# A change to a kernel

A Trainium2 kernel in raw Bass. Each change is traced through the code before it is run; then its result is given, and at the end why.

## The inputs

From the reference program:

~~~python
kernel_name = 'mk_xattn_seq_d2_seqx_r8_3dee25'
~~~

The reference program's inputs, by name, type and shape:

~~~text
x: float32 [2, 512, 128]
ctx_1024: float32 [2, 77, 128]
L0_xattn_ln1_g: float32 [128]
L0_xattn_ln1_b: float32 [128]
L0_xattn_ln2_g: float32 [128]
L0_xattn_ln2_b: float32 [128]
L0_xattn_ln3_g: float32 [128]
L0_xattn_ln3_b: float32 [128]
L0_xattn_a1_wq: float32 [128, 128]
L0_xattn_a1_wk: float32 [128, 128]
L0_xattn_a1_wv: float32 [128, 128]
L0_xattn_a1_wo: float32 [128, 128]
L0_xattn_a1_bo: float32 [128]
L0_xattn_a2_wq: float32 [128, 128]
L0_xattn_a2_wk: float32 [128, 128]
L0_xattn_a2_wv: float32 [128, 128]
L0_xattn_a2_wo: float32 [128, 128]
L0_xattn_a2_bo: float32 [128]
L0_xattn_ff_w1: float32 [128, 1024]
L0_xattn_ff_b1: float32 [1024]
L0_xattn_ff_w2: float32 [512, 128]
L0_xattn_ff_b2: float32 [128]
L0_xattn_d_q1: float32 [1]
L0_xattn_d_k1: float32 [1]
L0_xattn_d_v1: float32 [1]
L0_xattn_d_w1: float32 [1]
L0_xattn_d_q2: float32 [1]
L0_xattn_d_k2: float32 [1]
L0_xattn_d_v2: float32 [1]
L0_xattn_d_w2: float32 [1]
L1_xattn_W_qkv: float32 [128, 384]
L1_xattn_W_self_out: float32 [128, 128]
L1_xattn_W_q: float32 [128, 128]
L1_xattn_W_kv: float32 [128, 256]
L1_xattn_W_cross_out: float32 [128, 128]
L1_xattn_W1: float32 [128, 512]
L1_xattn_b1: float32 [512]
L1_xattn_W2: float32 [512, 128]
L1_xattn_b2: float32 [128]
L1_xattn_ln1_scale: float32 [128]
L1_xattn_ln1_bias: float32 [128]
L1_xattn_ln2_scale: float32 [128]
L1_xattn_ln2_bias: float32 [128]
L1_xattn_ln3_scale: float32 [128]
L1_xattn_ln3_bias: float32 [128]
~~~

## The kernel

This version passes the check below. Parts that the changes do not touch are left out, as marked.

~~~python
import struct
from contextlib import ExitStack
import concourse.bass as bass
from concourse import mybir
F32 = mybir.dt.float32
BF16 = mybir.dt.bfloat16
FP16 = mybir.dt.float16
ALU = mybir.AluOpType
ACT = mybir.ActivationFunctionType
AX = mybir.AxisListType
P = 128
B, N, M = 2, 512, 77
H, DH = 16, 8
# ... lines 14 to 16 left out
NC = F2 // P
# ... lines 18 to 20 left out
RND = 1.5 * 2.0 ** 23
H16 = 1024.0
BIG = 1.0e30
PARTS = 3
# ... lines 25 to 27 left out
G4 = 4
# ... lines 29 to 31 left out
AHEAD = 5
# ... lines 33 to 35 left out
GH = 4
# ... lines 37 to 44 left out
SQUARE = ["L0_xattn_a1_wq", "L0_xattn_a1_wk", "L0_xattn_a1_wv", "L0_xattn_a1_wo",
# ... lines 46 to 48 left out
def build(nc, ins, out):
    ctx = ExitStack()
    with ctx:
        def sb(name, shape, dt=F32):
            return ctx.enter_context(nc.sbuf_tensor(name, shape, dt))
        def sem(name):
            return ctx.enter_context(nc.semaphore(name))
# ... lines 56 to 63 left out
        ident = sb("ident", [P, P])
# ... lines 65 to 68 left out
        headmask = sb("headmask", [P, H])
# ... lines 70 to 74 left out
        rscal = sb("rscal", [P, 8])
        lgs = sb("lgs", [P, 2])
# ... lines 77 to 79 left out
        wsq = {n: sb("w_" + n, [P, P]) for n in SQUARE}
# ... lines 81 to 85 left out
        w1 = sb("w1", [P, F2])
        w2 = sb("w2", [P, NC, P])
        ctx_tok = sb("ctx_tok", [M, B, P])
        ctxT = sb("ctxT", [P, B * M])
        qt = sb("qt", [P, N])
# ... lines 91 to 107 stand in the diff
        otok = sb("otok", [P, B, N])
        oT = xhat[:].rearrange("p n d -> p (n d)")
        k2T = sb("k2T", [P, B * M], BF16)
        k2bd = sb("k2bd", [P, B, G4, M], BF16)
        v2i = sb("v2i", [M, B, P], BF16)
        kT1 = sb("kT1", [P, B * M])
        k1bd = sb("k1bd", [P, B, G4, M])
        v1x = sb("v1x", [M, B * H * VE + 32])
        xs, xp0, xp1, xn0, xn1 = (arena[:, k * H * M:(k + 1) * H * M].rearrange("p (h m) -> p h m", h=H)
# ... lines 117 to 126 left out
        qp, kp = ([t[:, (3 * w) * N // 2:(3 * w + 3) * N // 2].bitcast(BF16).rearrange("p (t n) -> p t n", t=PARTS)
                   for t in (share[:], arena[:, 0:3 * N])] for w in range(2))
# ... lines 129 to 131 left out
        nm = sb("nm", [P, B, NB * H])
        nm_r = sb("nm_r", [P, 2, NB * H])
        nmp = sb("nmp", [P, NB, PARTS, H], BF16)
        nmT = sb("nmT", [PARTS * H, N], BF16)
        pt1 = arena[:].rearrange("p (r g n) -> p r g n", r=2, g=GH)
# ... lines 137 to 142 stand in the diff
        ld = {n: sem("ld_" + n) for n in ["x0", "x1", "ln1", "rows", "scal", "w_a1", "w_ctx", "w_a2", "wo", "ctx",
                                          "bias", "ff", "l1a", "l1b"]}
        k_ident, k_head, k_rest, k_ids = (sem("k_" + n) for n in ["ident", "head", "rest", "ids"])
        consts_dve = sem("consts_dve")
        cols_ps = sem("cols_ps")
        cols_all = sem("cols_all")
        ln_chain, ln_var, ln_rstd, ln_xhat, ln_T, ln_out = (sem("ln_" + n) for n in
                                                            ["chain", "var", "rstd", "xhat", "T", "out"])
# ... lines 151 to 159 stand in the diff
        ctx_T = sem("ctx_T")
        ctx_Ts = sem("ctx_Ts")
        x_scores, x_max, x_sub, x_exp, x_chain, x_norm, x_16, x_T, x_evac, x_pv = (sem("x_" + n) for n in
            ["scores", "max", "sub", "exp", "chain", "norm", "16", "T", "evac", "pv"])
        y_scores, y_max, y_sub, y_exp, y_T, y_evac, y_pv, y_ox, y_oT, y_rec, y_norm = (sem("y_" + n) for n in
            ["scores", "max", "sub", "exp", "T", "evac", "pv", "ox", "oT", "rec", "norm"])
        f_mm, f_act, f_mul, f_out, g_mm, g_act, g_out = (sem("f_" + n) for n in
            ["mm", "act", "mul", "out", "mm1", "act1", "out1"])
        s_hi, s_r, s_mid, s_lo, s_v, s_ones, y_q, s_w = (sem("s_" + n) for n in
            ["hi", "r", "mid", "lo", "v", "ones", "yq", "w"])
        k_ones = sem("k_ones")
        k_head4 = sem("k_head4")
        s_scr, k_scr = ([sem(n + str(b)) for b in range(B)] for n in ["s_scr", "k_scr"])
        s_stk = {n + str(b): sem("s_stk_" + n + str(b)) for n in "qk" for b in range(B)}
        m_scores, m_max, m_chain, m_parts, m_T, m_Ts, m_scr, m_row = (sem("m_" + n) for n in
            ["scores", "max", "chain", "parts", "T", "Ts", "scr", "row"])
        p_scores, p_exp, p_pv, p_ox, p_T, p_rec, p_norm = (sem("p_" + n) for n in
            ["scores", "exp", "pv", "ox", "T", "rec", "norm"])
        stored = sem("stored")
# ... lines 179 to 181 left out
        def feat(b):
            return slice(N * b, N * b + N)
# ... lines 184 to 196 left out
        def _(sp):
# ... lines 198 to 200 left out
            sp.dma_start(x[:, tok(0), :], xv[:, tok(0), :]).then_inc(ld["x0"], 16)
            for r in range(2):
                row(LN_NAMES[r], r).then_inc(ld["ln1"], 16)
            sp.dma_start(x[:, tok(1), :], xv[:, tok(1), :]).then_inc(ld["x1"], 16)
            for n in ["L0_xattn_a1_wq", "L0_xattn_a1_wk", "L0_xattn_a1_wv"]:
                sp.dma_start(wsq[n][:], ins[n]).then_inc(ld["w_a1"], 16)
            sp.dma_start(ctx_tok[:], ins["ctx_1024"].rearrange("b m d -> m b d")).then_inc(ld["ctx"], 16)
            for n in ["L0_xattn_a2_wk", "L0_xattn_a2_wv"]:
                sp.dma_start(wsq[n][:], ins[n]).then_inc(ld["w_ctx"], 16)
            sp.dma_start(wkv[:], ins["L1_xattn_W_kv"]).then_inc(ld["w_ctx"], 16)
            for r in range(2, len(LN_NAMES)):
                row(LN_NAMES[r], r).then_inc(ld["rows"], 16)
            sp.dma_start(vrows[COL_B1_0:COL_B1_1, :], ins["L0_xattn_ff_b1"].rearrange("(a n) -> a n", n=P))\
                .then_inc(ld["rows"], 16)
            sp.dma_start(vrows[COL_B1_1:VROWS, :], ins["L1_xattn_b1"].rearrange("(a n) -> a n", n=P))\
                .then_inc(ld["rows"], 16)
            for n in BIASES:
                sp.dma_start(bias_bc[n][:], ins[n].partition_broadcast(P)).then_inc(ld["bias"], 16)
            for n in ["L0_xattn_a1_wo", "L0_xattn_a2_wo"]:
                sp.dma_start(wsq[n][:], ins[n]).then_inc(ld["wo"], 16)
            sp.dma_start(wsq["L0_xattn_a2_wq"][:], ins["L0_xattn_a2_wq"]).then_inc(ld["w_a2"], 16)
            sp.dma_start(ffw1[:], ins["L0_xattn_ff_w1"]).then_inc(ld["ff"], 16)
            sp.dma_start(ffw2[:], ins["L0_xattn_ff_w2"].rearrange("(c p) n -> p c n", p=P)).then_inc(ld["ff"], 16)
            sp.dma_start(wqkv[:], ins["L1_xattn_W_qkv"]).then_inc(ld["l1a"], 16)
            for n in ["L1_xattn_W_self_out", "L1_xattn_W_q", "L1_xattn_W_cross_out"]:
                sp.dma_start(wsq[n][:], ins[n]).then_inc(ld["l1a"], 16)
# ... lines 227 to 232 stand in the diff
                sp.dma_start(scr_k[b, 0:PARTS].rearrange("t p n -> p t n"), kp[b]).then_inc(k_scr[b], 16)
                sp.dma_start(scr_k[b, PARTS:].rearrange("t p n -> p t n"), kp[b][:, 0:PARTS - 1, :])\
                    .then_inc(k_scr[b], 16)
                sp.wait_ge(s_scr[b], 16)
                for u in range(PARTS):
                    at = PARTS * u * DH
                    sp.dma_start(q_st[at:at + PARTS * DH, b * H * N:(b + 1) * H * N],
                                 scr_q[b].rearrange("t (d h) n -> (t d) (h n)", d=DH)).then_inc(s_stk["q%d" % b], 16)
                sp.wait_ge(k_scr[b], 32)
                sp.wait_ge(a_pv, 2 * B * H)
                for u in range(PARTS):
                    at = PARTS * u * DH
                    sp.dma_start(k_st[at:at + PARTS * DH, b * H * N:(b + 1) * H * N],
                                 scr_k[b, u:u + PARTS].rearrange("t (d h) n -> (t d) (h n)", d=DH))\
                        .then_inc(s_stk["k%d" % b], 16)
            sp.wait_ge(k_ones, 1)
            sp.dma_start(k_st[DATA:ROWS, :].rearrange("t (h n) -> t h n", n=N),
                         ones_k[:].unsqueeze(1).to_broadcast([PARTS, B * H, N])).then_inc(s_ones, 16)
            for b in range(B):
                sp.wait_ge(m_Ts, b + 1)
                sp.dma_start(scr_m[b], nmT[:]).then_inc(m_scr, 16)
                sp.wait_ge(m_scr, 16 * (b + 1))
                sp.dma_start(q_st[DATA:ROWS, b * H * N:(b + 1) * H * N].rearrange("t (h n) -> t h n", h=H),
                             scr_m[b].rearrange("(t h) n -> t h n", t=PARTS)).then_inc(m_row, 16)
            for b in range(B):
                sp.wait_ge(res_ready, 5 * B + b + 1)
                sp.dma_start(out[b].rearrange("(n p) d -> p n d", p=P), x[:, tok(b), :]).then_inc(stored, 16)
            sp.wait_ge(stored, 16 * B)
        @block.gpsimd
        def _(pool):
            pool.memset(ident[:], 0.0).then_inc(k_ident, 1)
            pool.memset(neghalf[:], -0.5).then_inc(k_ident, 1)
            pool.memset(ones_row[:], 1.0).then_inc(k_ident, 1)
# ... lines 266 to 271 stand in the diff
                               pattern=[[-DH, H]], channel_multiplier=1).then_inc(k_head, 1)
            pool.wait_ge(k_head, 2)
            pool.affine_select(out=headmask[:], in_=headmask[:], compare_op=ALU.is_ge, fill=0.0, base=DH - 1,
                               pattern=[[DH, H]], channel_multiplier=-1).then_inc(k_head, 1)
            def rstd_of(g):
                b = g % B
                pool.wait_ge(ln_var, g + 1)
# ... lines 279 to 295 stand in the diff
            rstd_of(1)
            pool.memset(v1x[:], 1.0).then_inc(k_rest, 1)
            def l1_constants():
                pool.memset(mask_qk[:], 0.0).then_inc(k_rest, 1)
                pool.memset(mask_kq[:], 0.0).then_inc(k_rest, 1)
# ... lines 301 to 307 left out
            def block_diagonal(src, dst):
                for b in range(B):
                    pool.tensor_tensor(dst[:, b], src[:, b * M:(b + 1) * M].unsqueeze(1).to_broadcast([P, G4, M]),
                                       headmask4[:].unsqueeze(2).to_broadcast([P, G4, M]), ALU.mult).then_inc(c_bd, 1)
            for i in range(2):
                for j in range(2):
                    quantise(i, i, j)
            def quantise_heads(first, last):
                with pool.Fori(first, last) as k:
                    for r in range(2):
                        for j in range(2):
                            quantise(2 * k + r, r, j)
            quantise_heads(1, 8)
            pool.wait_ge(k_head4, 1)
            pool.wait_ge(q_int, 7)
            block_diagonal(k2T, k2bd)
# ... lines 324 to 332 stand in the diff
                if not (isinstance(v, int) and v < 2):
                    pool.wait_ge(x_16, v - 1)
                pool.nop(nofuse=True)
                pool.tensor_tensor(xnr[r], xpr[r], xrec[:, r, :].unsqueeze(2).to_broadcast([P, H, M]), ALU.mult)\
                    .then_inc(x_norm, 1)
# ... lines 338 to 340 left out
            with pool.Fori(1, NB) as k:
# ... lines 342 to 346 left out
            pool.wait_ge(q_int, 10)
            pool.tensor_copy(wqk.rearrange("p (w d h) -> p w d h", w=2, d=DH),
                             wqkv[:, 0:2 * P].rearrange("p (w h d) -> p w d h", w=2, d=DH)).then_inc(s_w, 1)
# ... lines 350 to 356 left out
        def _(act):
            for k, n in enumerate(SCALARS):
                act.dma_start(scal_row[0:1, k:k + 1], ins[n].rearrange("(a n) -> a n", a=1)).then_inc(ld["scal"], 16)
            def norm_out(g):
                s, b = g // B, g % B
                act.wait_ge(ln_T, g + 1)
                if g == 0:
                    act.wait_ge(consts_dve, 1)
                nc.scalar.activation(nT[:, feat(b)], ps[:, glue_banks(s, b)[0], :], ACT.Identity,
                                     bias=cols[:, 2 * s + 1:2 * s + 2], scale=cols[:, 2 * s:2 * s + 1])\
                    .then_inc(ln_out, 1)
            def out_T(g):
                b = g % B
                bank = glue_banks(after_attention(g), b)[0]
                act.wait_ge(o_T, g + 1)
                nc.scalar.activation(oT[:, feat(b)], ps[:, bank, :], ACT.Copy).then_inc(o_Ts, 1)
            def integers(n, dst, rows=P, width=N):
                act.wait_ge(qclip, n)
                nc.scalar.activation(dst, qt2[0:rows, 0:width], ACT.Copy, bias=-RND).then_inc(q_int, 1)
            act.wait_ge(k_ident, 4)
# ... lines 377 to 389 stand in the diff
                nc.scalar.activation(ctxT[:], ps[:, 7, 0:B * M], ACT.Copy).then_inc(ctx_Ts, 1)
            def kv1_copies():
                act.wait_ge(cols_all, 1)
                nc.scalar.activation(cols[:, 2:VROWS], ps[:, 7, 162:160 + VROWS], ACT.Copy).then_inc(c_kv1, 1)
                nc.scalar.activation(kT1[:], ps[:, 7, 0:B * M], ACT.Copy).then_inc(c_kv1, 1)
                act.wait_ge(k_rest, 1)
# ... lines 396 to 441 stand in the diff
                    act.wait_ge(x_norm, v - 1)
                nc.scalar.activation(xpr[r], xs, ACT.Exp, scale=lgs[:, 1:2]).then_inc(x_exp, 1)
            def cross_16(v, r):
                act.wait_ge(x_norm, v + 1)
                if not (isinstance(v, int) and v == 0):
                    act.wait_ge(x_T, v)
                nc.scalar.activation(x16[:], xnr[r], ACT.Copy, bias=H16).then_inc(x_16, 1)
# ... lines 449 to 467 left out
            for b in range(B):
                for c in range(NC):
# ... lines 470 to 473 left out
                    nc.scalar.activation(gact[:, c % 2, :], ps[:, 4 * b + 2 * (c % 2), :], ACT.Gelu,
                                         bias=cols[:, COL_B1_0 + NC + c:COL_B1_0 + NC + c + 1]).then_inc(f_act, 1)
                if b == 0:
                    norm_out(5)
            for b in range(B):
                norm_out(6 + b)
                for w, dst in enumerate([qp[b], kp[b]]):
                    act.wait_ge(proj_done, 8 + 3 * b + w + 1)
                    nc.scalar.activation(dst[:, 0, :], ps[:, 4 * b + 1 + w, :], ACT.Copy).then_inc(s_hi, 1)
                for w, dst in enumerate([qp[b], kp[b]]):
                    act.wait_ge(s_r, 2 * b + w + 1)
                    nc.scalar.activation(dst[:, 1, :], res[:, w, :], ACT.Copy).then_inc(s_mid, 1)
# ... lines 486 to 570 left out
            def relu(b):
                for c in range(NC):
                    act.wait_ge(g_mm, NC * b + c + 1)
                    nc.scalar.activation(gg[:, c, feat(b)], ps[:, 4 * b + c, :], ACT.Relu,
                                         bias=cols[:, COL_B1_1 + c:COL_B1_1 + c + 1]).then_inc(g_act, 1)
# ... lines 576 to 580 left out
        def _(pe):
            mm = nc.tensor.matmul
# ... lines 583 to 589 left out
            def project(b, bank, w):
                return mm(ps[:, bank, :], w, nT[:, feat(b)], start=True, stop=True)
# ... lines 592 to 596 left out
            def out_T(g):
                b = g % B
                bank = glue_banks(after_attention(g), b)[0]
# ... lines 600 to 605 left out
                for n in range(NB):
                    t = pe.transpose(ps[:, bank, n * P:(n + 1) * P], otok[:, b, n * P:(n + 1) * P], ident[:])
                t.then_inc(o_T, 1)
            def out_proj(g, w):
                b = g % B
                bank = glue_banks(after_attention(g), b)[1]
                pe.wait_ge(o_Ts, g + 1)
                for n in range(NB):
                    t = mm(ps[:, bank, n * P:(n + 1) * P], oT[:, N * b + n * P:N * b + (n + 1) * P], w,
                           start=True, stop=True)
                t.then_inc(o_wo, 1)
            pe.wait_ge(k_ident, 4)
            pe.wait_ge(ld["ln1"], 32)
            pe.transpose(ps[:, 5, 0:2], vrows[0:2, :], ident[0:2, 0:2]).then_inc(cols_ps, 1)
            norm_T(0)
            pe.wait_ge(ld["scal"], 16 * 8)
# ... lines 622 to 649 stand in the diff
                    for b in range(B):
# ... lines 651 to 657 stand in the diff
                    mm(ps[:, 7, 0:B * M], wkv[:, 0:P], ctxT[:], start=True, stop=True)
                    for b in range(B):
                        t = mm(ps[0:M, 7, 256 + b * P:256 + (b + 1) * P], ctxT[:, b * M:(b + 1) * M],
                               wkv[:, P:2 * P], start=True, stop=True)
# ... lines 662 to 686 stand in the diff
                        at = (q * NB + k) * P
                        t = pe.transpose(bank16(4 + j)[:, at:at + P], p16[:, i % 2, j, q, k * P:(k + 1) * P],
                                         ident16[:])
                t.then_inc(a_T, 1)
            def pv(u):
                i, j = u // 2, u % 2
                b, h = i // H, i % H
                pe.wait_ge(a_evac, u + 1)
                for q in range(2):
                    for k in range(NB):
                        at = (2 * j + q) * P + h * DH
                        w = (NB * b + k) * P + h * DH
# ... lines 699 to 706 stand in the diff
                project(b, glue_banks(1, b)[1], wsq["L0_xattn_a2_wq"][:]).then_inc(proj_done, 1)
            def cross_scores(v):
                if v:
                    pe.wait_ge(x_sub, v)
                for k in range(4):
                    rows = slice(32 * k, 32 * k + 32)
                    t = mm(ps[:, k, 0:GH * M], qi[rows, v * P:(v + 1) * P], k2bd[rows, v // NB], start=True, stop=True)
# ... lines 714 to 721 left out
            def cross_pv(v):
                pe.wait_ge(x_evac, v + 1)
                for h in range(H):
                    at = (v % NB) * P + h * DH
                    t = mm(ps[:, 6 + v // NB, at:at + DH], xpT[:, h * P:(h + 1) * P],
# ... lines 727 to 754 stand in the diff
                    cross_scores(0)
            out_T(1)
            pe.wait_ge(a_evac, UNITS)
            for v in range(1, B * NB + 3):
                if v == NB:
                    pe.wait_ge(q_int, 10)
                if v == 1:
                    out_proj(1, wsq["L0_xattn_a1_wo"][:])
# ... lines 763 to 817 left out
            def max_scores(i, blocks):
                for q in blocks:
                    n = (q + 1) * P
                    bank, ring = (q, NB) if i < H + AHEAD else (q % 2, 2)
# ... lines 822 to 825 left out
                    mm(ps[:, bank, q * P:n], identb[:], mask_qk[:], start=False, stop=True).then_inc(m_scores, 1)
# ... lines 827 to 832 left out
            def project_q(b):
                pe.wait_ge(ln_out, 8 + b + 1)
                project(b, glue_banks(4, b)[1], wsq["L1_xattn_W_q"][:]).then_inc(proj_done, 1)
            def scores_T(i, blocks):
                for k in blocks:
# ... lines 838 to 840 left out
                    bank, at = [(2, 0), (3, 0), (4, 0), (3, N - P)][k]
# ... lines 842 to 846 left out
            def pv1(group, blocks):
                b, r = group // GH, group % 2
                for k in blocks:
# ... lines 850 to 853 left out
                    for g in range(GH):
                        w = (NB * b + k) * H * VE + ((group % GH) * GH + g) * VE
                        t = mm(ps[32 * g:32 * g + 32, 5 + r, k * P:N], v1[:, w:w + 32],
# ... lines 857 to 860 left out
            def out_T1(group):
                pe.wait_ge(p_ox, group + 1)
                if group:
                    pe.wait_ge(p_norm, group)
                for q in range(NB):
                    t = pe.transpose(ps[:, 7, q * P:(q + 1) * P], ox[:, q * P:(q + 1) * P], ident[:])
# ... lines 867 to 873 stand in the diff
            pe.wait_ge(k_rest, 6)
            pe.wait_ge(s_stk["q0"], 16 * PARTS)
            pe.wait_ge(s_stk["k0"], 16 * PARTS)
            for i in range(H):
                max_scores(i, range(NB))
                keep_busy(FILL)
            shift_T(0)
            pe.wait_ge(s_stk["q1"], 16 * PARTS)
            pe.wait_ge(s_stk["k1"], 16 * PARTS)
# ... lines 883 to 916 left out
            def cross1_scores(v):
                if v:
                    pe.wait_ge(y_sub, v)
                for k in range(4):
                    rows = slice(32 * k, 32 * k + 32)
# ... lines 922 to 995 left out
        def _(dve):
            quantisations = [0]
            ts, tt = nc.vector.tensor_scalar, nc.vector.tensor_tensor
            sv = scal[:].rearrange("p (l k) -> p k l", l=2)
            def constants():
# ... lines 1001 to 1004 left out
                nc.vector.scalar_tensor_tensor(out=lgs[:], in0=sv[:, 0, :], scalar=SCALE, in1=sv[:, 1, :],
                                               op0=ALU.mult, op1=ALU.mult).then_inc(consts_dve, 1)
                tt(ods[:], sv[:, 2, :], sv[:, 3, :], ALU.mult).then_inc(consts_dve, 1)
                dve.wait_ge(consts_dve, 5)
            def norm_stats(g, eps):
# ... lines 1010 to 1022 left out
                ts(vareps[:, tok(b)], mv[:, tok(b), 1], eps, None, ALU.add).then_inc(ln_var, 1)
# ... lines 1024 to 1030 left out
            def quantise(src, r, rows, n):
                if quantisations[0]:
                    dve.wait_ge(qclip, quantisations[0])
                ts(qt[0:rows, 0:n], src, r, RND, ALU.mult, ALU.add).then_inc(qchain, 1)
                dve.wait_ge(qchain, quantisations[0] + 1)
                if quantisations[0]:
                    dve.wait_ge(q_int, quantisations[0])
                ts(qt2[0:rows, 0:n], qt[0:rows, 0:n], RND - 128.0, RND + 127.0, ALU.max, ALU.min).then_inc(qclip, 1)
                quantisations[0] += 1
            def residual(b, bank_view):
                return tt(x[:, tok(b), :], bank_view, x[:, tok(b), :], ALU.add).then_inc(res_ready, 1)
            def add_bias(b, name, norms, count):
                dve.wait_ge(ln_xhat, norms)
                bc = bias_bc[name][:].unsqueeze(1).to_broadcast([P, NB, P])
                tt(x[:, tok(b), :], x[:, tok(b), :], bc, ALU.add).then_inc(bias_in, 1)
                dve.wait_ge(bias_in, count)
            norm_stats(0, EPS0)
            dve.wait_ge(cols_ps, 1)
            nc.vector.tensor_copy(cols[:, 0:2], ps[:, 5, 0:2]).then_inc(consts_dve, 1)
            norm_apply(0)
# ... lines 1051 to 1079 stand in the diff
                dve.wait_ge(a_exp, 4 * i + 2 * j + 2)
                if not (isinstance(i, int) and i == 0):
                    dve.wait_ge(a_scaled, 2 * i + j - 1)
                nc.vector.reciprocal(rsum[:, j, :], psums[:, j, :]).then_inc(a_rec, 1)
            def evacuate(i, j):
                dve.wait_ge(a_T, 2 * i + j + 1)
# ... lines 1086 to 1125 stand in the diff
                    step(i)
            def output0(b, stage):
                ts(otok[:, b, :], ps[:, 6 + b, :], ods[:, stage:stage + 1], None, ALU.mult).then_inc(o_tok, 1)
# ... lines 1129 to 1151 stand in the diff
            def bc(t):
                return t[:].rearrange("p (k h) -> p k h", k=4).unsqueeze(3).to_broadcast([P, 4, 4, M])
            def shifted(v, scores_sem, max_sem, exp_sem, sub_sem):
                dve.wait_ge(scores_sem, v + 1)
                nc.vector.tensor_reduce(xmax[:].rearrange("p (k h) -> p k h", k=4), s_view, AX.X, ALU.max)\
                    .then_inc(max_sem, 1)
                dve.wait_ge(max_sem, v + 1)
                if not (isinstance(v, int) and v == 0):
                    dve.wait_ge(exp_sem, v)
                tt(heads4(xs), s_view, bc(xmax), ALU.subtract).then_inc(sub_sem, 1)
            def cross_rec(v, r):
# ... lines 1163 to 1165 left out
                ts(xtmp[:], xsum[:], scal[:, 7:8], None, ALU.mult).then_inc(x_chain, 1)
# ... lines 1167 to 1170 left out
            def cross_evac(v):
# ... lines 1172 to 1174 left out
                ts(xpT.rearrange("m (k n) -> m k n", k=2), ps[0:M, 4:6, :].bitcast(FP16), H16, 255.0,
                   ALU.subtract, ALU.min).then_inc(x_evac, 1)
# ... lines 1177 to 1181 left out
            dve.wait_ge(a_pv, 2 * B * H)
# ... lines 1183 to 1256 left out
            def shift_parts(b):
                src = nm[:, b].rearrange("p (q h) -> p q h", q=NB)
# ... lines 1259 to 1271 left out
            def group_out(group, b):
# ... lines 1273 to 1275 left out
                dst = otok[:, b, :].rearrange("p (q r) -> p q r", q=NB)
                at = (group - b * GH) * GH * DH
# ... lines 1278 to 1354 left out
~~~

## The check

Each version is built for the chip and then run in the instruction-level simulator with its race detector on. The run must end, and the outputs must be finite and agree with the reference within bounds. A version can fail by a data race, a semaphore race, a deadlock, NaN or inf, wrong values, a read of memory that it has not written, or a refusal by the build. The simulator fills memory that was never written with NaN and refuses most reads of bytes that still belong to an earlier tile.

## Change 1, to the kernel above

~~~diff
--- before.py
+++ after.py
@@ -91,17 +91,21 @@
         qt2 = sb("qt2", [P, N])
         wqk = qt2[:, 0:2 * P]
         qi = sb("qi", [P, B * N], BF16)
-        ki = sb("ki", [P, B * N], BF16)
         vi = sb("vi", [P, B * NB * P], BF16)
         q_st = sb("q_st", [ROWS, B * H * N], BF16)
         k_st = sb("k_st", [P, B * H * N], BF16)
+        q4, k4 = (k_st[:, w * B * G4 * N:(w + 1) * B * G4 * N].rearrange("p (b t n) -> p b t n", b=B, t=G4)
+                  for w in range(2))
+        kparts = k_st[:, 2 * B * G4 * N:2 * B * G4 * N + B * PARTS * N].rearrange("p (b t n) -> p b t n", b=B, t=PARTS)
+        place_q = sb("place_q", [32, P], BF16)
+        place_k = sb("place_k", [32, P + PARTS * DH], BF16)
         arena = sb("arena", [P, 2 * GH * HW])
-        pexp = arena[:, 0:4 * N].rearrange("p (j q n) -> p j q n", j=2, q=2)
+        pexp = arena[:, 0:8 * N].rearrange("p (r j q n) -> p r j q n", r=2, j=2, q=2)
+        kscaled = arena[:, 8 * N:9 * N]
         psums = sb("psums", [P, 2, 2])
         rsum = sb("rsum", [P, 2, 2])
         prec = sb("prec", [P, 2, 2])
         nmax = sb("nmax", [P, 2, 2])
-        nbias = sb("nbias", [P, 2, 2])
         share = sb("share", [P, 6 * N])
         p16 = share[:, 0:4 * N].bitcast(FP16).rearrange("p (r j q n) -> p r j q n", r=2, j=2, q=2)
         pT = share[:, 4 * N:6 * N].bitcast(BF16).rearrange("p (j q k n) -> p j q k n", j=2, q=2, k=NB)
@@ -137,6 +141,7 @@
         gact = sb("gact", [P, 2, N])
         gg = arena[:, GH * HW:GH * HW + NC * B * N].rearrange("p (c n) -> p c n", c=NC)
         ps = ctx.enter_context(nc.psum_tensor("ps", [P, 8, N], F32))
+        scr_i = nc.dram_tensor("scr_i", [B, 1 + PARTS, P, N], BF16, kind="Internal").ap()
         scr_q = nc.dram_tensor("scr_q", [B, PARTS, P, N], BF16, kind="Internal").ap()
         scr_k = nc.dram_tensor("scr_k", [B, 2 * PARTS - 1, P, N], BF16, kind="Internal").ap()
         scr_m = nc.dram_tensor("scr_m", [B, PARTS * H, N], BF16, kind="Internal").ap()
@@ -151,9 +156,11 @@
         res_ready = sem("res_ready")
         proj_done = sem("proj_done")
         qchain, qclip, q_int = (sem(n) for n in ["qchain", "qclip", "q_int"])
-        a_mask, a_mask_hi, a_mask1 = sem("a_mask"), sem("a_mask_hi"), sem("a_mask1")
-        a_scores, a_max, a_bias, a_exp, a_rec, a_scaled, a_quant, a_T, a_evac, a_pv = (sem("a_" + n) for n in
-            ["scores", "max", "bias", "exp", "rec", "scaled", "quant", "T", "evac", "pv"])
+        i_hi, i_r, i_mid, i_lo, i_place, i_ps, i_q0, i_k0 = (sem("i_" + n) for n in
+            ["hi", "r", "mid", "lo", "place", "ps", "q0", "k0"])
+        i_scr, i_stk = ([sem(n + str(b)) for b in range(B)] for n in ["i_scr", "i_stk"])
+        a_scores, a_max, a_exp, a_rec, a_scaled, a_quant, a_T, a_evac, a_pv = (sem("a_" + n) for n in
+            ["scores", "max", "exp", "rec", "scaled", "quant", "T", "evac", "pv"])
         o_tok, o_T, o_Ts, o_wo = (sem("o_" + n) for n in ["tok", "T", "Ts", "wo"])
         c_ready, c_kv1, c_bd = (sem("c_" + n) for n in ["ready", "kv1", "bd"])
         bias_in = sem("bias_in")
@@ -227,6 +234,20 @@
             sp.dma_start(w1[:], ins["L1_xattn_W1"]).then_inc(ld["l1b"], 16)
             sp.dma_start(w2[:], ins["L1_xattn_W2"].rearrange("(c p) n -> p c n", p=P)).then_inc(ld["l1b"], 16)
             for b in range(B):
+                first = 1 - b
+                sp.wait_ge(q_int, [2, 5][b])
+                sp.dma_start(scr_i[b, 0], qi[:, feat(b)]).then_inc(i_scr[b], 16)
+                sp.wait_ge(i_lo, b + 1)
+                sp.dma_start(scr_i[b, 1:].rearrange("t p n -> p t n"), kparts[:, b]).then_inc(i_scr[b], 16)
+                sp.wait_ge(i_scr[b], 32)
+                for g in range(G4):
+                    for p in range(PARTS):
+                        at = 32 * g + DH * p
+                        for dst, src in ((q4, 0), (k4, 1 + p)):
+                            sp.dma_start(dst[at:at + DH, b, first:, :],
+                                         scr_i[b, src].rearrange("(t g d) n -> g d t n", t=G4, g=G4)[g, :, first:, :])\
+                                .then_inc(i_stk[b], 16)
+            for b in range(B):
                 sp.wait_ge(s_lo, 2 * b + 1)
                 sp.dma_start(scr_q[b].rearrange("t p n -> p t n"), qp[b]).then_inc(s_scr[b], 16)
                 sp.wait_ge(s_lo, 2 * b + 2)
@@ -266,6 +287,16 @@
             pool.wait_ge(k_ident, 3)
             pool.affine_select(out=ident[:], in_=ident[:], compare_op=ALU.not_equal, fill=1.0, base=0,
                                pattern=[[-1, P]], channel_multiplier=1).then_inc(k_ident, 1)
+            pool.memset(place_q[:], 0.0).then_inc(i_place, 1)
+            pool.memset(place_k[:], 0.0).then_inc(i_place, 1)
+            pool.wait_ge(i_place, 2)
+            pool.wait_ge(k_ident, 4)
+            corner = ident[0:32, 0:32].rearrange("r (g d) -> r g d", g=G4)
+            for p in range(PARTS):
+                pool.tensor_copy(place_q[:].rearrange("r (g c) -> r g c", g=G4)[:, :, DH * p:DH * p + DH], corner)\
+                    .then_inc(i_place, 1)
+            pool.tensor_copy(place_k[:, PARTS * DH:].rearrange("r (g c) -> r g c", g=G4)[:, :, 0:DH], corner)\
+                .then_inc(i_place, 1)
             pool.memset(headmask[:], 1.0).then_inc(k_head, 1)
             pool.wait_ge(k_head, 1)
             pool.affine_select(out=headmask[:], in_=headmask[:], compare_op=ALU.is_ge, fill=0.0, base=0,
@@ -279,17 +310,12 @@
                 pool.tensor_tensor(rstd[:, tok(b)], vareps[:, tok(b)], neghalf[:], ALU.pow).then_inc(ln_rstd, 1)
             def quantise(i, r, j):
                 u = 2 * i + j
-                pool.wait_ge(a_rec, u + 1)
-                if not (isinstance(i, int) and i < 1):
-                    pool.wait_ge(a_quant, u - 1)
-                pool.nop(nofuse=True)
-                pool.tensor_scalar(prec[:, j, :], rsum[:, j, :], rscal[:, 3:4], None, ALU.mult).then_inc(a_scaled, 1)
                 pool.wait_ge(a_scaled, u + 1)
                 if not (isinstance(i, int) and i < 2):
                     pool.wait_ge(a_T, u - 3)
                 pool.nop(nofuse=True)
                 for q in range(2):
-                    w = pool.tensor_scalar(p16[:, r, j, q, :], pexp[:, j, q, :], prec[:, j, q:q + 1], H16,
+                    w = pool.tensor_scalar(p16[:, r, j, q, :], pexp[:, r, j, q, :], prec[:, j, q:q + 1], H16,
                                            ALU.mult, ALU.add)
                 w.then_inc(a_quant, 1)
             rstd_of(0)
@@ -324,9 +350,9 @@
             quantise_heads(8, 9)
             pool.wait_ge(c_kv1, 3)
             block_diagonal(kT1, k1bd)
-            quantise_heads(9, 11)
+            quantise_heads(9, 12)
             rstd_of(2)
-            quantise_heads(11, B * H // 2)
+            quantise_heads(12, B * H // 2)
             l1_constants()
             def normalise(v, r):
                 pool.wait_ge(x_chain, 3 * v + 3)
@@ -377,13 +403,18 @@
             nc.scalar.activation(ident16[:], ident[:], ACT.Copy).then_inc(k_ids, 1)
             nc.scalar.activation(identb[:], ident[:], ACT.Copy).then_inc(k_ids, 1)
             norm_out(0)
-            integers(1, qi[:, feat(0)])
-            integers(2, ki[:, feat(0)])
-            act.wait_ge(k_head, 3)
-            act.wait_ge(q_int, 2)
-            for h in range(2):
-                nc.scalar.activation(k_st[:, h * N:(h + 1) * N], ki[:, feat(0)], ACT.Copy,
-                                     scale=headmask[:, h:h + 1]).then_inc(a_mask, 1)
+            def key_part(n, b):
+                if n == 0:
+                    act.wait_ge(q_int, 3 * b + 1)
+                    nc.scalar.activation(kparts[:, b, 0, :], kscaled, ACT.Copy).then_inc(i_hi, 1)
+                else:
+                    act.wait_ge(i_r, b + 1)
+                    nc.scalar.activation(kparts[:, b, 1, :], kscaled, ACT.Copy).then_inc(i_mid, 1)
+            key_part(0, 0)
+            integers(2, qi[:, feat(0)])
+            key_part(1, 0)
+            act.wait_ge(i_ps, 1)
+            nc.scalar.activation(q4[:, 0, 0, :], ps[:, 4, :], ACT.Copy).then_inc(i_q0, 1)
             integers(3, vi[:, feat(0)])
             def context_copy():
                 act.wait_ge(ctx_T, 1)
@@ -396,46 +427,57 @@
                 nc.scalar.activation(v1x[:, 0:B * H * VE].rearrange("m (r e) -> m r e", e=VE)[:, :, 0:DH],
                                      ps[0:M, 7, 256:512].rearrange("m (r e) -> m r e", e=DH), ACT.Copy)\
                     .then_inc(c_kv1, 1)
-            def exps(i, j):
+            def scaled(i, j):
+                u = 2 * i + j
+                act.wait_ge(a_rec, u + 1)
+                if not (isinstance(i, int) and i < 1):
+                    act.wait_ge(a_quant, u - 1)
+                nc.scalar.activation(prec[:, j, :], rsum[:, j, :], ACT.Copy, scale=rscal[:, 3:4]).then_inc(a_scaled, 1)
+            def exps(i, r, j):
                 u = 2 * i + j
                 act.wait_ge(a_max, u + 1)
-                nc.scalar.activation(nbias[:, j, :], nmax[:, j, :], ACT.Copy, scale=lgs[:, 0:1]).then_inc(a_bias, 1)
-                act.wait_ge(a_bias, u + 1)
+                if not (isinstance(i, int) and i < 2):
+                    act.wait_ge(a_quant, u - 3)
+                for q in range(2):
+                    nc.scalar.activation(pexp[:, r, j, q, :], ps[:, 2 * j + q, :], ACT.Exp, bias=nmax[:, j, q:q + 1],
+                                         accum_out=psums[:, j, q:q + 1]).then_inc(a_exp, 1)
+            def exp_head(i, r):
+                exps(i, r, 0)
                 if not (isinstance(i, int) and i == 0):
-                    act.wait_ge(a_quant, u - 1)
-                for q in range(2):
-                    nc.scalar.activation(pexp[:, j, q, :], ps[:, 2 * j + q, :], ACT.Exp,
-                                         bias=nbias[:, j, q:q + 1], scale=lgs[:, 0:1],
-                                         accum_out=psums[:, j, q:q + 1]).then_inc(a_exp, 1)
+                    scaled(i - 1, 1)
+                exps(i, r, 1)
+                scaled(i, 0)
             def exp_scores(first, last):
-                with act.Fori(first, last) as i:
-                    for j in range(2):
-                        exps(i, j)
-            for i in range(15):
-                for j in range(2):
-                    exps(i, j)
+                with act.Fori(first, last) as k:
+                    for r in range(2):
+                        exp_head(2 * k + r, r)
+            for i in range(H):
+                exp_head(i, i % 2)
                 if i == 1:
                     norm_out(1)
                 if i == 4:
-                    integers(4, qi[:, feat(1)])
+                    key_part(0, 1)
                 if i == 6:
-                    integers(5, ki[:, feat(1)])
-                if i == 8:
+                    key_part(1, 1)
+                if i == 7:
+                    integers(5, qi[:, feat(1)])
+                if i == 9:
                     integers(6, vi[:, feat(1)])
-                if i == 9:
+                if i == 10:
                     context_copy()
-                if i == 11:
+                if i == 13:
                     integers(7, k2T[:], width=B * M)
                     integers(8, v2i[:].rearrange("m b n -> m (b n)"), rows=M, width=B * P)
-                if i == 14:
+                if i == 15:
                     kv1_copies()
-            exp_scores(15, 20)
+            exp_scores(8, 11)
             out_T(0)
-            exp_scores(20, 26)
+            exp_scores(11, 14)
             norm_out(2)
-            exp_scores(26, 28)
+            exp_scores(14, 15)
             integers(9, qi[:, feat(0)])
-            exp_scores(28, B * H)
+            exp_scores(15, 16)
+            scaled(B * H - 1, 1)
             def cross_exp(v, r):
                 act.wait_ge(x_sub, v + 1)
                 if not (isinstance(v, int) and v < 2):
@@ -622,28 +664,28 @@
             mm(ps[:, 6, 0:8], ones_row[:], scal_row[:], start=True, stop=True).then_inc(cols_ps, 1)
             pe.wait_ge(ld["w_a1"], 48)
             pe.wait_ge(ln_out, 1)
-            project(0, 1, wsq["L0_xattn_a1_wq"][:]).then_inc(proj_done, 1)
-            project(0, 2, wsq["L0_xattn_a1_wk"][:]).then_inc(proj_done, 1)
+            project(0, 1, wsq["L0_xattn_a1_wk"][:]).then_inc(proj_done, 1)
+            project(0, 2, wsq["L0_xattn_a1_wq"][:]).then_inc(proj_done, 1)
             project_tok(0, 3, wsq["L0_xattn_a1_wv"][:]).then_inc(proj_done, 1)
             def prepare(u):
                 if u == 2:
                     norm_T(1)
                 if u == 6:
                     pe.wait_ge(ln_out, 2)
-                    project(1, 7, wsq["L0_xattn_a1_wq"][:]).then_inc(proj_done, 1)
+                    project(1, 7, wsq["L0_xattn_a1_wk"][:]).then_inc(proj_done, 1)
                 if u == 10:
                     pe.wait_ge(qchain, 4)
-                    project(1, 7, wsq["L0_xattn_a1_wk"][:]).then_inc(proj_done, 1)
+                    project(1, 7, wsq["L0_xattn_a1_wq"][:]).then_inc(proj_done, 1)
                 if u == 14:
                     pe.wait_ge(qchain, 5)
                     project_tok(1, 7, wsq["L0_xattn_a1_wv"][:]).then_inc(proj_done, 1)
-                if u == 18:
+                if u == 19:
                     pe.wait_ge(qchain, 6)
                     pe.wait_ge(ld["ctx"], 16)
                     for b in range(B):
                         t = pe.transpose(ps[:, 7, M * b:M * b + M], ctx_tok[:, b, :], ident[0:M, 0:M])
                     t.then_inc(ctx_T, 1)
-                if u == 22:
+                if u == 23:
                     pe.wait_ge(ld["w_ctx"], 48)
                     pe.wait_ge(ctx_Ts, 1)
                     mm(ps[:, 7, 0:B * M], wsq["L0_xattn_a2_wk"][:], ctxT[:], start=True, stop=True)
@@ -651,7 +693,7 @@
                         t = mm(ps[0:M, 7, 256 + b * P:256 + (b + 1) * P], ctxT[:, b * M:(b + 1) * M],
                                wsq["L0_xattn_a2_wv"][:], start=True, stop=True)
                     t.then_inc(c_ready, 1)
-                if u == 27:
+                if u == 28:
                     pe.wait_ge(qchain, 8)
                     pe.wait_ge(ld["rows"], 16 * len(LN_NAMES))
                     pe.transpose(ps[:, 7, 160:160 + VROWS], vrows[:], ident[0:VROWS, 0:VROWS])
@@ -662,25 +704,25 @@
                     t.then_inc(cols_all, 1)
             def scores(u):
                 i, j = u // 2, u % 2
-                b = i // H
-                if i < 2:
-                    pe.wait_ge(a_mask, i + 1)
-                elif i < H:
-                    pe.wait_ge(a_mask_hi, i - 1)
-                else:
-                    pe.wait_ge(a_mask1, i - H + 1)
+                b, h = i // H, i % H
+                t, g = h // G4, h % G4
+                if u == 2 * G4:
+                    pe.wait_ge(i_stk[0], 2 * 16 * G4 * PARTS)
+                elif u == 2 * H:
+                    pe.wait_ge(i_stk[1], 2 * 16 * G4 * PARTS)
+                rows = slice(32 * g, 32 * g + PARTS * DH)
                 for q in range(2):
                     if u >= 2:
                         pe.wait_ge(a_exp, 2 * u + q - 3)
-                    at = b * N + (2 * j + q) * P
-                    mm(ps[:, 2 * j + q, :], qi[:, at:at + P], k_st[:, i * N:(i + 1) * N],
+                    at = (2 * j + q) * P
+                    mm(ps[:, 2 * j + q, :], q4[rows, b, t, at:at + P], k4[rows, b, t, :],
                        start=True, stop=True).then_inc(a_scores, 1)
             def transposes(u):
                 i, j = u // 2, u % 2
                 if u >= 2:
                     pe.wait_ge(a_evac, u - 1)
                 for _ in range(FILL_UNIT):
-                    mm(ps[:, 4 + j, :], ki[:, 0:P], ki[:, feat(0)], start=True, stop=True)
+                    mm(ps[:, 4 + j, :], vi[:, 0:P], vi[:, feat(0)], start=True, stop=True)
                 pe.wait_ge(a_quant, u + 1)
                 for q in range(2):
                     for k in range(NB):
@@ -699,8 +741,18 @@
                         t = mm(ps[:, 6 + b, at:at + DH], pT[:, j, q, k, :], vi[:, w:w + DH],
                                start=(k == 0), stop=(k == NB - 1))
                 t.then_inc(a_pv, 1)
+            pe.wait_ge(i_place, 6)
             pe.wait_ge(q_int, 2)
+            pe.wait_ge(consts_dve, 1)
+            mm(ps[:, 4, :], place_q[:], qi[0:32, feat(0)], start=True, stop=True).then_inc(i_ps, 1)
+            pe.wait_ge(i_lo, 1)
+            for p in range(PARTS):
+                t = mm(ps[:, 5, :], place_k[:, DH * (PARTS - p):DH * (PARTS - p) + P], kparts[0:32, 0, p, :],
+                       start=(p == 0), stop=(p == PARTS - 1))
+            t.then_inc(i_ps, 1)
             pe.wait_ge(k_ids, 2)
+            pe.wait_ge(i_q0, 1)
+            pe.wait_ge(i_k0, 1)
             def project_q0(b):
                 pe.wait_ge(ld["w_a2"], 16)
                 pe.wait_ge(ln_out, 2 + b + 1)
@@ -727,28 +779,28 @@
                            v2i[:, v // NB, h * DH:(h + 1) * DH], start=True, stop=True)
                 t.then_inc(x_pv, 1)
             UNITS = 2 * B * H
-            for u in range(UNITS + 4):
+            for u in range(UNITS + 5):
                 if u == 1:
                     pe.wait_ge(q_int, 3)
                 if u < UNITS:
                     scores(u)
-                if 3 <= u < UNITS + 3:
-                    transposes(u - 3)
-                if u == 36:
+                if 4 <= u < UNITS + 4:
+                    transposes(u - 4)
+                if u == 37:
                     pe.wait_ge(c_kv1, 3)
-                if u >= 4:
-                    pv(u - 4)
+                if u >= 5:
+                    pv(u - 5)
                 prepare(u)
-                if u == 38:
+                if u == 40:
                     pe.wait_ge(ld["wo"], 32)
                     out_T(0)
-                if u == 40:
+                if u == 45:
                     out_proj(0, wsq["L0_xattn_a1_wo"][:])
-                if u == 49:
+                if u == 52:
                     norm_T(2)
-                if u == 53:
+                if u == 58:
                     project_q0(0)
-                if u == UNITS + 2:
+                if u == UNITS + 3:
                     pe.wait_ge(a_exp, 2 * UNITS)
                     pe.wait_ge(c_bd, 2)
                     pe.wait_ge(q_int, 9)
@@ -867,7 +919,7 @@
                 t.then_inc(p_T, 1)
             def keep_busy(n):
                 for _ in range(n):
-                    mm(ps[:, 4, :], ki[:, 0:P], qi[:, feat(0)], start=True, stop=True)
+                    mm(ps[:, 4, :], vi[:, 0:P], qi[:, feat(0)], start=True, stop=True)
             keep_busy(FILL0)
             pe.wait_ge(s_v, 1)
             pe.wait_ge(s_lo, 2)
@@ -1051,29 +1103,37 @@
             norm_stats(1, EPS0)
             constants()
             norm_apply(1)
-            for k in range(3):
-                dve.wait_ge(proj_done, k + 1)
-                quantise(ps[:, 1 + k, :], rscal[:, k:k + 1], P, N)
-            def quantise_b1(k):
-                dve.wait_ge(proj_done, 3 + k + 1)
-                quantise(ps[:, 7, :], rscal[:, k:k + 1], P, N)
+            def project_quantise(n, bank, column):
+                dve.wait_ge(proj_done, n)
+                quantise(ps[:, bank, :], rscal[:, column:column + 1], P, N)
+            def key_scaled(b):
+                dve.wait_ge(qclip, 3 * b + 1)
+                if b:
+                    dve.wait_ge(i_lo, 1)
+                ts(kscaled, qt2[:], RND, lgs[:, 0:1], ALU.subtract, ALU.mult).then_inc(q_int, 1)
+            def key_rest(b):
+                dve.wait_ge(i_hi, b + 1)
+                tt(kscaled, kscaled, kparts[:, b, 0, :], ALU.subtract).then_inc(i_r, 1)
+            def key_low(b):
+                dve.wait_ge(i_mid, b + 1)
+                tt(kparts[:, b, 2, :], kscaled, kparts[:, b, 1, :], ALU.subtract).then_inc(i_lo, 1)
+            project_quantise(1, 1, 1)
+            key_scaled(0)
+            project_quantise(2, 2, 0)
+            key_rest(0)
+            project_quantise(3, 3, 2)
+            key_low(0)
+            dve.wait_ge(i_ps, 2)
+            nc.vector.tensor_copy(k4[:, 0, 0, :], ps[:, 5, :]).then_inc(i_k0, 1)
             def quantise_context():
                 dve.wait_ge(c_ready, 1)
                 quantise(ps[:, 7, 0:B * M], rscal[:, 5:6], P, B * M)
                 quantise(ps[0:M, 7, 256:512], rscal[0:M, 6:7], M, B * P)
-            def mask_k0(h):
-                ts(k_st[:, h * N:(h + 1) * N], ki[:, feat(0)], headmask[:, h:h + 1], None, ALU.mult)\
-                    .then_inc(a_mask_hi, 1)
             dve.wait_ge(k_head, 3)
-            dve.wait_ge(q_int, 2)
-            for h in range(2, 4):
-                mask_k0(h)
             nc.vector.tensor_reduce(headmask4[:], headmask[:].rearrange("p (k j) -> p j k", j=G4), AX.X, ALU.add)\
                 .then_inc(k_head4, 1)
             def row_max(i, j):
                 dve.wait_ge(a_scores, 4 * i + 2 * j + 2)
-                if not (isinstance(i, int) and i == 0):
-                    dve.wait_ge(a_bias, 2 * i + j - 1)
                 nc.vector.tensor_reduce(nmax[:, j, :], ps[:, 2 * j:2 * j + 2, :], AX.X, ALU.max, negate=True)\
                     .then_inc(a_max, 1)
             def row_rec(i, j):
@@ -1086,40 +1146,37 @@
                 if not (isinstance(i, int) and i == 0):
                     dve.wait_ge(a_pv, 2 * i + j - 1)
                 ts(pT[:, j], bank16(4 + j), H16, 255.0, ALU.subtract, ALU.min).then_inc(a_evac, 1)
-            def mask_k1(i):
-                ts(k_st[:, bass.ds((H + i) * N, N)], ki[:, feat(1)], headmask[:, bass.ds(i, 1)], None, ALU.mult)\
-                    .then_inc(a_mask1, 1)
             def step(i, full=True):
                 row_max(i, 0)
                 row_rec(i - 1, 1)
                 if full:
-                    evacuate(i - 2, 1)
+                    evacuate(i - 2, 0)
                 row_max(i, 1)
                 row_rec(i, 0)
-                evacuate(i - 1, 0)
+                if full:
+                    evacuate(i - 2, 1)
             row_max(0, 0)
             row_max(0, 1)
             row_rec(0, 0)
             for i in range(1, H):
                 step(i, i > 1)
-                if i + 3 < H:
-                    mask_k0(i + 3)
                 if i == 3:
-                    quantise_b1(0)
+                    project_quantise(4, 7, 1)
+                    key_scaled(1)
                 if i == 5:
-                    quantise_b1(1)
+                    key_rest(1)
+                if i == 6:
+                    project_quantise(5, 7, 0)
                 if i == 7:
-                    quantise_b1(2)
-                    dve.wait_ge(q_int, 5)
-                if i >= 8:
-                    mask_k1(2 * i - 16)
-                    mask_k1(2 * i - 15)
-                if i == 9:
+                    key_low(1)
+                if i == 8:
+                    project_quantise(6, 7, 2)
+                if i == 10:
                     dve.wait_ge(ld["bias"], 16 * len(BIASES))
                     add_bias(0, BIASES[0], 1, 1)
-                if i == 11:
+                if i == 12:
                     quantise_context()
-                if i == 13:
+                if i == 14:
                     add_bias(1, BIASES[0], 2, 2)
             def steps(first, last):
                 with dve.Fori(first, last) as i:
@@ -1129,23 +1186,23 @@
             def quantise_q0(b):
                 dve.wait_ge(proj_done, 6 + b + 1)
                 quantise(ps[:, glue_banks(1, b)[1], :], rscal[:, 4:5], P, N)
-            steps(H, 19)
+            steps(H, 20)
             dve.wait_ge(a_pv, 2 * H)
             output0(0, 0)
-            steps(19, 21)
+            steps(20, 24)
             dve.wait_ge(o_wo, 1)
             residual(0, ps[:, 6, :])
             norm_stats(2, EPS0)
-            steps(21, 24)
+            steps(24, 26)
             norm_apply(2)
             add_bias(0, BIASES[1], 3, 3)
-            steps(24, 28)
+            steps(26, 30)
             quantise_q0(0)
-            steps(28, B * H)
+            steps(30, B * H)
             row_rec(B * H - 1, 1)
-            evacuate(B * H - 2, 1)
-            evacuate(B * H - 1, 0)
-            evacuate(B * H - 1, 1)
+            for i in (B * H - 2, B * H - 1):
+                for j in range(2):
+                    evacuate(i, j)
             s_view = ps[:, 0:4, 0:4 * M].rearrange("p k (h m) -> p k h m", h=4)
             def heads4(t):
                 return t.rearrange("p (k h) m -> p k h m", k=4)
~~~

### Trace

1. Hunks in order.
- Buffers: `ki`, `nbias` dropped; `q4`, `k4`, `kparts` are views of `k_st`; `place_q`, `place_k` added; `pexp` gets a ring of 2; `kscaled` sits at arena 8N:9N.
- DRAM `scr_i`. Semaphores: `i_*` added, `a_mask*`, `a_bias` removed.
- SP: store of q integers and key parts, then 24 restacking DMAs per b.
- Pool: placement matrices; `quantise` loses the `prec` op; loop cuts move.
- ACT: `key_part`, a `q4` copy from bank 4, `scaled`, `exp_head`, new places for `integers`.
- PE: wk before wq; `prepare` at 19, 23, 28; K=24 scores; placement matmuls in banks 4 and 5; pipeline one unit deeper; fillers read `vi`.
- DVE: `project_quantise`, `key_scaled`, `key_rest`, `key_low`, `k4` copy; `step` reordered; projections, biases and context work moved to other heads.

2. Views. `k_st` has 2·16·512 = 16384 bf16 columns. `q4` and `k4` take 4096 each and `kparts` 3072, ending at 11264. They are disjoint and inside. `pexp` ends at arena column 4096 and `kscaled` at 4608; the existing cross views reach 5·16·77 = 6160. Do the cross views overwrite live `pexp`? `cross_scores(0)` is now at u = UNITS+3, where `transposes(UNITS-1)` has just waited for `a_quant` UNITS, so every Pool read is over. Closed.

3. Placement. `i_place` counts 2 memsets, 3 copies and 1 copy = 6, matching `pe.wait_ge(i_place, 6)`. `place_q[r, 32g+8p+d]` is 1 for r = 8g+d, so bank 4 holds head g in rows 32g+8p+d. In `place_k` the ones are at column 24+32g+d; the slice for part p starts at 24-8p, giving row 32g+8p+d. The widest slice is 24:152, and the width is 152. Bank 5 was read by the `cols` copy, covered by `consts_dve` 1. Later filler writes to 4 and 5 follow `i_q0` and `i_k0`. Closed.

4. DMAs. Per b there are 4·3·2 = 24 at 16, total 384, equal to `2 * 16 * G4 * PARTS`. SP waits `i_scr[b]` 32 between store and load, the full completion count the Trainium skill's DMA page requires. For b=0, t=0 comes from the PSUM copies; t=1 is first read at u=8, behind the wait. For b=1 the wait at u=32 covers all t. Score operands start at partition 0, 32, 64 or 96. Different row tiles reuse one bank only two units later, behind `a_exp`. Closed.

5. Key parts, b=0. `key_scaled(0)` waits `qclip` 1 and raises `q_int` to 1. ACT copies hi (`i_hi`), then `integers(2)` makes `q_int` 2. DVE subtracts (`i_r`), ACT copies mid (`i_mid`), and DVE writes low (`i_lo`). Each in-place use of `kscaled` follows the reader's semaphore. Are increments of `q_int` from two engines ambiguous? Quantisation n+1 writes `qt2` only after `q_int >= n`, so the values arrive in order: 1 DVE, 2 and 3 ACT, 4 DVE, 5 and 6 ACT. Closed.

6. Rings. `exps` for unit u waits `a_quant` u-3, so unit u-4, the last user of its `pexp` slot, is finished. `nmax[:, j]` is rewritten after `a_scores` of unit u; `scores(u)` waited for `a_exp` 2u-2, which covers both exps of unit u-2. Before `exps` writes `psums`, `scaled(i-1, j)` on ACT has waited for the matching `a_rec`. `prec` is guarded by `a_quant` u-1. No hole.

7. Start of the loop: `step(2)` calls `evacuate(0, 0)`, needing `transposes(0)`, issued at PE u=4. `row_max(2, 0)` needs `scores(4)`, and `row_max(2, 1)` needs `scores(5)`, issued before `pv(0)`. These proceed.

8. Middle placements for b=1.
- Projection 4 (u=6) is quantised after `step(3)`; `key_part(0, 1)` follows head 4 on ACT, and `key_rest(1)` follows step 5.
- Projection 5 (u=10) is quantised after step 6. PE at u=14 waits `qchain` 5; step 6 needs scores through u=13 and `a_T` 10, reached at u=13.
- `key_part(1, 1)` is after ACT head 6, `key_low(1)` after step 7.
- Quantisation 6 is after step 8; its `q_int` 5 wait is met by `integers(5)` after ACT head 7, whose maxima came in step 7.
- `integers(6)` is after ACT head 9, making `q_int` 6. `context_copy` after head 10 meets `ctx_T` from u=19, before PE needs it at u=23.

9. Context quantisation. DVE has `if i == 12: quantise_context()`, ACT has `if i == 13: integers(7, ...)`. Does DVE need an ACT result inside this call? Six quantisations came before: 1 to 3 for b=0, 4 to 6 for b=1. The first context call (7) waits `q_int` 6, met by head 9 or soon after, then raises `qclip` to 7. The second call (8) enters with `quantisations[0]` = 7. It waits `qclip` 7, writes `qt`, raises `qchain` to 8, then runs `dve.wait_ge(q_int, quantisations[0])`, that is `q_int >= 7`.

10. Who raises `q_int` to 7? `key_scaled` supplies only values 1 and 4. The next increment is `integers(7, k2T[:], ...)` on ACT, after `exp_head(13, 1)`. That call begins with `exps(13, 1, 0)`, which has u=26 and runs `act.wait_ge(a_max, 27)`.

11. Who raises `a_max` to 27? `row_max(0, 0)` and `row_max(0, 1)` give 2, and steps 1 to 12 give 24 more: total 26. The 27th is `row_max(13, 0)`, first instruction of `step(13)`, behind the DVE wait on `q_int` 7. DVE waits on ACT and ACT waits on DVE. The old code had both at i == 11, so ACT needed no maxima later than those of the step DVE had completed.

12. Could another engine break the cycle? Pool and PE increment neither `q_int` nor `a_max` in printed lines. PE reaches u=23 and supplies `c_ready`, so DVE does arrive at the wait. PE's `qchain` 8 wait at u=28 is met, but `scores` for unit 28 needs `a_exp` of unit 26, so PE stalls too. SP's work for b=1 does not touch the cycle.

13. Weighing. Buffer sharing, placement, counts and ring guards hold. The cycle between DVE after step 12 (`q_int` 7) and ACT at head 13 (`a_max` 27) is met on every schedule, and no race was found before it. The run is expected to stop there with no engine able to proceed.

Verdict before the run: it deadlocks (chance of passing: 3 in 100).

### Result

The version deadlocked.

~~~text
DeadlockException: Deadlock detected!
simulate(): machine quiescent with 42 timeline(s) still parked — deadlock:
  core 0 I-149: parked on SemWait { wait: SyncWait { sync_type: semaphore, id: 194, ant_name: Some("s_lo"), wait_mode: sem_ge_imm, wait_value: Some(1), wait_reg: None }, receive_overhead_ns: 0 }
  core 0 I-2113: parked on SemWait { wait: SyncWait { sync_type: semaphore, id: 151, ant_name: Some("a_evac"), wait_mode: sem_ge_imm, wait_value: Some(23), wait_reg: None }, receive_overhead_ns: 29 }
~~~

## Trying a fix

Steps 9 to 11 found it. The cut message agrees: after step 12 `a_evac` is 22, so PE's wait for 23 is `pv(22)` at u=27, needing `step(13)`. The `s_lo` 1 line is SP's later store, a bystander. `integers(7, ...)` must precede `exp_head(13, 1)`.

~~~diff
--- before.py
+++ after.py
@@ -466,5 +466,5 @@
                 if i == 10:
                     context_copy()
-                if i == 13:
+                if i == 12:
                     integers(7, k2T[:], width=B * M)
                     integers(8, v2i[:].rearrange("m b n -> m (b n)"), rows=M, width=B * P)
~~~

Head 12 on ACT needs only maxima and reciprocals from steps up to 12, all issued before `quantise_context()`. ACT then meets `qclip` 7, raises `q_int` to 7 and frees the second quantisation. `c_ready` comes from PE at u=23, before the stall. No count or buffer changes. The later waits at u=28, 40, 45, 52 and 58 recount without a cycle. The remaining risk is a hidden race or wrong value in the large change. Chance of passing: 88 in 100.

The patched version passed the check.

The run confirms that moving both `integers` calls one head earlier cures the deadlock; the patched version was not run on a chip. It adds no wait and gives up only the one-head lag between DVE's context quantisation and ACT's copies. The forecast's "needs only maxima and reciprocals" is false: head 12 also waits for Pool, with `a_quant` 23 in `scaled(12, 0)`.

## Why change 1 failed

The deciding rule is in the code: each engine issues its waits in program order, so a cycle forms when the increment that each of two engines waits for stands behind the other's wait. Before the change the shared index, `i == 11`, kept ACT's answer ahead of the next step's maxima. A chip would hang too; the Trainium skill's page on debugging hangs names unsatisfiable semaphore waits as a usual cause.

The trace in hindsight. The verdict was right, and steps 9 to 11 decided it; their counts hold.

Step 12 names the wrong place for PE's stall. It puts it at `scores` for unit 28, but PE never gets to u = 28. At u = 27 `scores(27)` and `transposes(23)` pass, then `pv(22)` stops for want of an evacuation from `step(13)`. The cycle is unaffected.

The patched version leaves the views, placement, DMA totals and rings of steps 2 to 8 as they were and passes, which settles those doubts for the simulator only. The deciding steps rested on no left-out line.

To carry over. When calls are rescheduled between two engines' unrolled loops, recount for each moved wait the value already supplied. A consumer that must answer inside another engine's call after step n must, until it has answered, need nothing that the other engine makes in step n+1 or later.
